# A change to a kernel

A Trainium2 kernel in raw Bass. Each change is traced through the code before it is run; then its result is given, and at the end why.

## The inputs

From the reference program:

~~~python
kernel_name = 'mk_decoder_postln_d1_seqx_r8_f8f59e'
~~~

The reference program's inputs, by name, type and shape:

~~~text
x: float32 [16, 100, 128]
ctx_1024: float32 [16, 1444, 128]
fside_Bx16_0: float32 [16, 16]
L0_attn_g_norm: float32 [128]
L0_attn_w_qkv: float32 [128, 384]
L0_attn_b_qkv: float32 [384]
L0_attn_w_proj: float32 [128, 128]
L0_attn_b_proj: float32 [128]
L0_xattn_ln1_w: float32 [128]
L0_xattn_ln1_b: float32 [128]
L0_xattn_ln2_w: float32 [128]
L0_xattn_ln2_b: float32 [128]
L0_xattn_Wq: float32 [128, 1024]
L0_xattn_Wkv: float32 [128, 2048]
L0_xattn_Wout: float32 [1024, 128]
L0_ffn_w_q: float32 [128, 2048]
L0_ffn_bn_gamma: float32 [2048]
L0_ffn_bn_beta: float32 [2048]
L0_ffn_keys: float32 [8, 32, 2, 128]
L0_ffn_down_embed: float32 [1024, 128]
L0_ffn_up_embed: float32 [1024, 128]
~~~

## The kernel

This version passes the check below. Parts that the changes do not touch are left out, as marked.

~~~python
from contextlib import ExitStack
import concourse.bass as bass
from concourse import mybir
F32 = mybir.dt.float32
F16 = mybir.dt.float16
BF16 = mybir.dt.bfloat16
U32 = mybir.dt.uint32
ALU = mybir.AluOpType
ACT = mybir.ActivationFunctionType
AX_X = mybir.AxisListType.X
P = 128
B, S, D = 16, 100, 128
NT = B * S
G = 4
NG = B // G
T = 1444
TF = T // P
TR = T - TF * P
NTILE = TF + 1
H, DH = 16, 64
HQ = H * S
PW = NTILE * P
# ... lines 23 to 26 left out
ATT_SCALE = LN3 / float(D) ** 0.5
# ... lines 28 to 32 left out
def front(nc, a, m, ps):
    with ExitStack() as ctx:
        def sb(name, shape, dt=F32):
            return ctx.enter_context(nc.sbuf_tensor(name, shape, dt))
# ... lines 37 to 59 left out
        var2, rstd2, shift2 = (sb(n, [S, NG, 2, G]) for n in ("var2", "rstd2", "shift2"))
        wk_t, wq_t, wv_t, wout = (sb(n, [DH, H, D]) for n in ("wk_t", "wq_t", "wv_t", "wout"))
        wk_d, ksum = sb("wk_d", [D, H, DH]), sb("ksum", [D, H])
        prod = sb("prod", [D, H, D])
# ... lines 64 to 66 left out
        cx = m["context"]
        w2h, sc1, kb, x1 = m["w2h"], m["sc1"], m["kb"], m["x1"]
        qa_hi, qa_lo, ln_hi, ln_lo = m["qa_hi"], m["qa_lo"], m["ln_hi"], m["ln_lo"]
        ld_x = [sem(f"ld_x{c}") for c in range(NG)]
# ... lines 71 to 81 left out
        prod_ps, prod_done, qa_ps, qa_hi_done, qa_lo_done = (sem(n) for n in ("prod_ps", "prod_done", "qa_ps", "qa_hi_done", "qa_lo_done"))
        wvo_ps, wvo_done, w2_ps = sem("wvo_ps"), sem("wvo_done"), sem("w2_ps")
        ksum_done, kb_ps, kbar_done = sem("ksum_done"), sem("kb_ps"), sem("kbar_done")
        block = ctx.enter_context(nc.Block())
        def bank(k, parts, shape):
            names = " ".join("abc"[: len(shape)])
            n = 1
            for s in shape:
                n *= s
            v = ps[0:parts, k, 0:n]
            if len(shape) == 1:
                return v
            return v.rearrange(f"p ({names}) -> p {names}", **dict(zip("abc", shape)))
        def of(c):
            return slice(c * G, (c + 1) * G)
# ... lines 97 to 100 left out
        first, second = Batch(None, 0), Batch(None, 1)
# ... lines 102 to 104 left out
        def _(sp):
            def tokens_in(c):
                sp.dma_start(x_tok[:, of(c), :], a["x"].rearrange("b s d -> s b d")[:, of(c), :]).then_inc(ld_x[c], 16)
# ... lines 108 to 113 left out
            context_load(sp, cx, a, first)
# ... lines 115 to 119 left out
            sp.dma_start(wv_t[:, :, :], a["wv_t"]).then_inc(ld_v, 16)
            sp.dma_start(wout[:, :, :], a["wout_t"]).then_inc(ld_v, 16)
            context_load(sp, cx, a, second)
            sp.dma_start(side[:, :, :].rearrange("p b h -> p (b h)"),
                         a["fside_Bx16_0"].rearrange("b h -> (b h)").rearrange("(a n) -> a n", a=1).to_broadcast([D, B * H])).then_inc(ld_side, 16)
            context_turned(sp, cx, first, 0)
            context_turned(sp, cx, first, 1)
        @block.gpsimd
        def _(pool):
            def tokens_rstd(c):
                pool.wait_ge(square_chain, 3 * c + 3)
                pool.tensor_tensor(out=rr[:, of(c)], in0=ms[:, of(c)], in1=nhalf[0:S, 0:G], op=ALU.pow).then_inc(rr_done, 1)
            def norm_rstd(c):
                pool.wait_ge(stats_chain, 4 * c + 4)
                pool.tensor_tensor(out=rstd2[:, c, :, :].rearrange("s r b -> s (r b)"), in0=var2[:, c, :, :].rearrange("s r b -> s (r b)"),
                                   in1=nhalf[0:S, 0:2 * G], op=ALU.pow).then_inc(rstd_done, 1)
# ... lines 136 to 140 left out
            context_init(pool, cx)
# ... lines 142 to 144 left out
            for c in range(NG):
                tokens_rstd(c)
            pool.wait_ge(const_chain, 3)
            pool.wait_ge(ld_w, LD_W)
            pool.tensor_scalar(fold_k[:, :], ident[:, :], w1_col[:, 0:1], None, ALU.mult).then_inc(fold_done, 1)
            pool.wait_ge(fold_done, 1)
            pool.tensor_scalar(fold_k[0:1, 1:D], w1_col[0:1, 0:1].to_broadcast([1, D - 1]), -1.0, None, ALU.mult).then_inc(fold_done, 1)
            pool.memset(fold_k[:, 0:1], 0.0).then_inc(fold_done, 1)
            pool.wait_ge(fold_done, 3)
            pool.tensor_copy(fold_v[:, :], fold_k[:, :]).then_inc(fold_done, 1)
# ... lines 155 to 166 stand in the diff
                act.wait_ge(rr_done, c + 1)
                for b in range(c * G, (c + 1) * G):
                    ins = act.activation(xr[:, b, :], x_tok[:, b, :], ACT.Identity, scale=rr[:, b:b + 1])
                ins.then_inc(xr_done, 1)
            def hT_out(c):
                act.wait_ge(hT_ps, c + 1)
                act.activation(hT[:, tok(c)], bank(c, D, (G * S,)), ACT.Identity, scale=g_col[:, 0:1]).then_inc(hT_done, 1)
            def v_out(c):
                act.wait_ge(v_ps, c + 1)
                act.activation(v_sb[:, of(c), :], bank(c, S, (G, D)), ACT.Copy).then_inc(v_done, 1)
            def exponents(c):
                act.wait_ge(max_chain, 2 * c + 2)
                for j in range(G):
                    b = c * G + j
                    act.activation(prob[:, b, :], bank(c, S, (G, S))[:, j, :], ACT.Exp, bias=nb[:, b:b + 1],
                                   scale=ATT_SCALE, accum_out=rs[:, b:b + 1]).then_inc(exp_done, 1)
            def probT_out(c):
                act.wait_ge(pT_ps, c + 1)
                act.activation(probT[:, of(c), :], bank(c, S, (G, S)), ACT.Copy).then_inc(pT_done, 1)
            def oT_out(c):
                act.wait_ge(o_ps, c + 1)
                act.activation(oT[:, tok(c)], bank(c, D, (G * S,)), ACT.Identity, bias=b_qkv[:, 2:3]).then_inc(o_done, 1)
            def twice_normed(c):
                act.wait_ge(shift_done, c + 1)
                for j in range(G):
                    ins = act.activation(xn[:, c * G + j, :], z[:, c * G + j, :], ACT.Identity,
                                         bias=shift2[:, c, 1, j:j + 1], scale=rstd2[:, c, 1, j:j + 1])
                ins.then_inc(xn_done, 1)
            def once_normed(c):
                for j in range(G):
                    act.activation(x1[:, c * G + j, :], z[:, c * G + j, :], ACT.Identity,
                                   bias=shift2[:, c, 0, j:j + 1], scale=rstd2[:, c, 0, j:j + 1])
            def queries_hi(c):
                act.wait_ge(ln_done, c + 1)
                act.activation(ln_hi[:, tok(c)], lnT[:, tok(c)], ACT.Copy).then_inc(ln_split, 1)
            def prod_out(k):
                act.wait_ge(prod_ps, k + 1)
                act.activation(prod[:, of(k), :], bank(4 + k, D, (4, D)), ACT.Copy).then_inc(prod_done, 1)
            def qa_hi_out(k):
                act.wait_ge(qa_ps, k + 1)
                act.activation(qa_hi[:, of(k), :], bank(4 + k, D, (4, D)), ACT.Copy, scale=QA).then_inc(qa_hi_done, 1)
            for c in range(NG):
                tokens_scaled(c)
                if c == 0:
                    act.wait_ge(ld_w, LD_W)
# ... lines 212 to 253 stand in the diff
            for k in range(NG):
                act.wait_ge(w2_ps, k + 1)
                act.activation(w2h[:, of(k), 0:D], bank(4 + k, D, (4, D)), ACT.Copy)
        @block.vector
        def _(dve):
            def squares(c):
                dve.wait_ge(ld_x[c], 16)
                if c:
                    dve.wait_ge(square_chain, 3 * c)
                dve.tensor_tensor(out=sq[:, :, :], in0=x_tok[:, of(c), :], in1=x_tok[:, of(c), :], op=ALU.mult).then_inc(square_chain, 1)
                dve.wait_ge(square_chain, 3 * c + 1)
                dve.tensor_reduce(ms[:, of(c)], sq[:, :, :], AX_X, ALU.add).then_inc(square_chain, 1)
                dve.wait_ge(square_chain, 3 * c + 2)
                dve.tensor_scalar(ms[:, of(c)], ms[:, of(c)], 1.0 / D, EPS_RMS, ALU.mult, ALU.add).then_inc(square_chain, 1)
            def doubled(c):
                dve.scalar_tensor_tensor(out=z[:, of(c), :], in0=x_tok[:, of(c), :], scalar=2.0, in1=wide(bp_row[:, :], G),
                                         op0=ALU.mult, op1=ALU.add).then_inc(x2b_done, 1)
            def rotated(c, n):
                dst = (qT, kT)[n]
                dve.wait_ge(qk_ps, 2 * c + n + 1)
                if c or n:
                    dve.wait_ge(qk_done, 2 * c + n)
                dve.scalar_tensor_tensor(out=rot_a[:, :, :], in0=bank(4 + 2 * n, D, (G, S)), scalar=b_qkv[:, n:n + 1],
                                         in1=wide(cos_t, G), op0=ALU.add, op1=ALU.mult).then_inc(rot_done, 1)
                dve.scalar_tensor_tensor(out=rot_b[:, :, :], in0=bank(5 + 2 * n, D, (G, S)), scalar=b_swap[:, n:n + 1],
                                         in1=wide(sin_t, G), op0=ALU.add, op1=ALU.mult).then_inc(rot_done, 1)
                dve.wait_ge(rot_done, 4 * c + 2 * n + 2)
                dve.tensor_tensor(out=dst[:, tok(c)].rearrange("d (a s) -> d a s", a=G),
                                  in0=rot_a[:, :, :], in1=rot_b[:, :, :], op=ALU.add).then_inc(qk_done, 1)
            def maxima(c):
                dve.wait_ge(sc_ps, c + 1)
                dve.tensor_reduce(mx[:, of(c)], bank(c, S, (G, S)), AX_X, ALU.max).then_inc(max_chain, 1)
                dve.wait_ge(max_chain, 2 * c + 1)
                dve.tensor_scalar(nb[:, of(c)], mx[:, of(c)], -ATT_SCALE, None, ALU.mult).then_inc(max_chain, 1)
            def weights(c):
                dve.wait_ge(exp_done, (c + 1) * G)
                dve.reciprocal(rc[:, of(c)], rs[:, of(c)]).then_inc(prob_chain, 1)
                dve.wait_ge(prob_chain, 2 * c + 1)
                dve.tensor_tensor(out=prob[:, of(c), :], in0=prob[:, of(c), :],
                                  in1=rc[:, of(c)].rearrange("s (b a) -> s b a", a=1).to_broadcast([S, G, S]),
                                  op=ALU.mult).then_inc(prob_chain, 1)
            def stats(c):
                dve.wait_ge(y_ps, c + 1)
                dve.wait_ge(x2b_done, c + 1)
                dve.tensor_tensor(out=z[:, of(c), :], in0=bank(c, S, (G, D)), in1=z[:, of(c), :], op=ALU.add).then_inc(stats_chain, 1)
                dve.wait_ge(stats_chain, 4 * c + 1)
                for j in range(G):
                    ins = dve.bn_stats(bst[:, c * G + j, :], z[:, c * G + j, :])
                ins.then_inc(stats_chain, 1)
                dve.wait_ge(stats_chain, 4 * c + 2)
                for j in range(G):
                    ins = dve.bn_aggr(mv[:, c * G + j, :], bst[:, c * G + j, :])
                ins.then_inc(stats_chain, 1)
                dve.wait_ge(stats_chain, 4 * c + 3)
                dve.tensor_scalar(var2[:, c, 0, :], mv[:, of(c), 1], EPS, None, ALU.add)
                dve.tensor_scalar(var2[:, c, 1, :], mv[:, of(c), 1], 1.0 + EPS, EPS * EPS, ALU.mult, ALU.add).then_inc(stats_chain, 1)
            def shifts(c):
                dve.wait_ge(rstd_done, c + 1)
                for r in range(2):
                    ins = dve.scalar_tensor_tensor(out=shift2[:, c, r, :], in0=mv[:, of(c), 0], scalar=-1.0, in1=rstd2[:, c, r, :],
                                                   op0=ALU.mult, op1=ALU.mult)
                ins.then_inc(shift_done, 1)
            def queries_out(c):
                dve.wait_ge(ln_ps, c + 1)
                dve.tensor_scalar(lnT[:, tok(c)], bank(c, D, (G * S,)), w2_col[:, 0:1], b2_col[:, 0:1],
                                  ALU.mult, ALU.add).then_inc(ln_done, 1)
            def queries_lo(c):
                dve.wait_ge(ln_split, c + 1)
                dve.tensor_tensor(out=ln_lo[:, tok(c)], in0=lnT[:, tok(c)], in1=ln_hi[:, tok(c)], op=ALU.subtract)
            def qa_lo_out(k):
                dve.wait_ge(qa_hi_done, k + 1)
                dve.scalar_tensor_tensor(out=qa_lo[:, of(k), :], in0=bank(4 + k, D, (4, D)), scalar=QA, in1=qa_hi[:, of(k), :],
                                         op0=ALU.mult, op1=ALU.subtract).then_inc(qa_lo_done, 1)
# ... lines 327 to 331 left out
            rotated(0, 0)
            rotated(0, 1)
            dve.wait_ge(ld_late, LD_LATE)
            doubled(0)
            doubled(1)
            dve.wait_ge(cx.init_done, 3)
            for part in range(4):
                context_stats(dve, cx, first, part)
# ... lines 340 to 386 stand in the diff
            dve.tensor_tensor(out=kb[:, :, :], in0=side[:, :, :],
                              in1=kbar[:, :].rearrange("d (a h) -> d a h", a=1).to_broadcast([D, B, H]), op=ALU.mult)
        @block.tensor
        def _(pe):
            def turned_x(c):
                pe.wait_ge(xr_done, c + 1)
                for j in range(G):
                    last = pe.transpose(bank(c, D, (G, S))[:, j, :], xr[:, c * G + j, :], ident[0:S, 0:S])
                last.then_inc(hT_ps, 1)
            def queries_keys(c, n):
                pe.wait_ge(hT_done, c + 1)
                if c:
                    pe.wait_ge(qk_done, 2 * (c - 1) + n + 1)
                pe.matmul(bank(4 + 2 * n, D, (G * S,)), w_qkv[:, n * D:(n + 1) * D], hT[:, tok(c)], start=True, stop=True)
                pe.matmul(bank(5 + 2 * n, D, (G * S,)), w_swap[:, n * D:(n + 1) * D], hT[:, tok(c)], start=True, stop=True).then_inc(qk_ps, 1)
            def values(c):
                pe.wait_ge(hT_done, c + 1)
                for j in range(G):
                    b = c * G + j
                    last = pe.matmul(bank(c, S, (G, D))[:, j, :], hT[:, b * S:(b + 1) * S], w_qkv[:, 2 * D:3 * D], start=True, stop=True)
                last.then_inc(v_ps, 1)
            def scores(c):
                pe.wait_ge(qk_done, 2 * (c + 1))
                pe.wait_ge(v_done, c + 1)
                for j in range(G):
                    bs = slice((c * G + j) * S, (c * G + j + 1) * S)
                    last = pe.matmul(bank(c, S, (G, S))[:, j, :], qT[:, bs], kT[:, bs], start=True, stop=True)
                last.then_inc(sc_ps, 1)
            def prob_turned(c):
                pe.wait_ge(prob_chain, 2 * c + 2)
                for j in range(G):
                    last = pe.transpose(bank(c, S, (G, S))[:, j, :], prob[:, c * G + j, :], ident[0:S, 0:S])
                last.then_inc(pT_ps, 1)
            def weighted(c):
                pe.wait_ge(pT_done, c + 1)
                for j in range(G):
                    b = c * G + j
                    last = pe.matmul(bank(c, D, (G, S))[:, j, :], v_sb[:, b, :], probT[:, b, :], start=True, stop=True)
                last.then_inc(o_ps, 1)
            def projected(c):
                pe.wait_ge(o_done, c + 1)
                for j in range(G):
                    b = c * G + j
                    last = pe.matmul(bank(c, S, (G, D))[:, j, :], oT[:, b * S:(b + 1) * S], w_proj[:, :], start=True, stop=True)
                last.then_inc(y_ps, 1)
            def ln_turned(c):
                pe.wait_ge(xn_done, c + 1)
                for j in range(G):
                    last = pe.transpose(bank(c, D, (G, S))[:, j, :], xn[:, c * G + j, :], ident[0:S, 0:S])
                last.then_inc(ln_ps, 1)
            def keys_with_queries(k):
                pe.wait_ge(qk_done, 2 * NG - 1 if k < 2 else 2 * NG)
                for j in range(4):
                    h = 4 * k + j
                    last = pe.matmul(bank(4 + k, D, (4, D))[:, j, :], wk_t[:, h, :], wq_t[:, h, :], start=True, stop=True)
                last.then_inc(prod_ps, 1)
            def keys_folded(k):
                pe.wait_ge(prod_done, k + 1)
# ... lines 445 to 450 stand in the diff
            queries_keys(0, 0)
            turned_x(1)
# ... lines 453 to 504 stand in the diff
            pe.wait_ge(wvo_done, NG)
            for k in range(NG):
                pe.matmul(bank(4 + k, D, (4 * D,)), fold_v[:, :], prod[:, of(k), :].rearrange("d h n -> d (h n)"), start=True, stop=True).then_inc(w2_ps, 1)
class Batch:
    def __init__(self, i, off):
        self.i, self.off = i, off
    def val(self, coef, const):
        v = coef * self.off + const
        return v if self.i is None else self.i * (2 * coef) + v
    def next(self, n=1):
        return Batch(self.i, self.off + n)
    def is_last(self):
        return self.i is None and self.off == B - 1
    @property
    def par(self):
        return self.off % 2
    def index(self):
        return self.val(1, 0)
class Context:
    def __init__(self, sb, sem):
        self.raw = [sb(f"raw{i}", [P, NTILE, D]) for i in range(2)]
        self.cst = sb("cst", [P, NTILE, 6])
        self.cmv = [sb(f"cmv{i}", [P, NTILE, 2]) for i in range(2)]
        self.cve = sb("cve", [P, NTILE])
        self.crs = [sb(f"crs{i}", [P, NTILE]) for i in range(2)]
        self.xh = sb("xh", [P, NTILE, D])
        self.xa_hi = [sb(f"xa_hi{i}", [P, NTILE, D], F16) for i in range(2)]
# ... lines 532 to 538 stand in the diff
        self.ctx_ld = [sem(f"ctx_ld{i}") for i in range(2)]
        self.init_done, self.ctx_stat, self.ctx_rstd, self.xh_done = (sem(n) for n in ("init_done", "ctx_stat", "ctx_rstd", "xh_done"))
        self.xa_hi_done, self.xa_lo_done = sem("xa_hi_done"), sem("xa_lo_done")
        self.xa_mix_done, self.rows_done = sem("xa_mix_done"), sem("rows_done")
        self.pv_done = sem("pv_done")
        self.dve_waited = sem("dve_waited")
def context_init(pool, c):
    pool.memset(c.xh[:, :, :], 1.0).then_inc(c.init_done, 1)
    for i in range(2):
        pool.memset(c.cmv[i][:, :, :], 1.0).then_inc(c.init_done, 1)
# ... lines 549 to 553 left out
def context_load(sp, c, a, bt):
    src = a["ctx_1024"][bass.ds(bt.index(), 1), :, :].rearrange("a t d -> (a t) d")
    sp.dma_start(c.raw[bt.par][:, 0:TF, :],
                 src[0:TF * P, :].rearrange("(p j) d -> p j d", j=TF)).then_inc(c.ctx_ld[bt.par], 16)
    for k in range(COPIES):
        sp.dma_start(c.raw[bt.par][k * TR:(k + 1) * TR, TF, :], src[TF * P:T, :]).then_inc(c.ctx_ld[bt.par], 16)
def context_stats(dve, c, bt, part):
    if part == 0:
        dve.wait_ge(c.ctx_ld[bt.par], bt.val(8 * (1 + COPIES), 16 * (1 + COPIES) - 8 * (1 + COPIES) * bt.par))
        if bt.off >= 2:
            dve.wait_ge(c.xh_done, bt.val(1, -1))
            dve.wait_ge(c.ctx_rstd, bt.val(1, 0))
    if part < 3:
        for n in range(4 * part, 4 * part + 4):
            r = rows_of(n)
            ins = dve.bn_stats(c.cst[0:r, n, :], c.raw[bt.par][0:r, n, :])
        if part == 2:
            ins.then_inc(c.ctx_stat, 1)
    else:
        dve.wait_ge(c.ctx_stat, bt.val(3, 1))
        dve.sem_inc(c.dve_waited, 1)
        for n in range(NTILE):
            r = rows_of(n)
            ins = dve.bn_aggr(c.cmv[bt.par][0:r, n, :], c.cst[0:r, n, :])
        ins.then_inc(c.ctx_stat, 1)
        dve.wait_ge(c.ctx_stat, bt.val(3, 2))
        if bt.off >= 1:
            dve.wait_ge(c.ctx_rstd, bt.val(1, 0))
        dve.tensor_scalar(c.cve[:, :], c.cmv[bt.par][:, :, 1], EPS, None, ALU.add).then_inc(c.ctx_stat, 1)
def context_rstd(pool, c, nhalf, bt):
    pool.wait_ge(c.ctx_stat, bt.val(3, 3))
    if bt.off >= 2:
        pool.wait_ge(c.xh_done, bt.val(1, -1))
    pool.tensor_tensor(out=c.crs[bt.par][:, :], in0=c.cve[:, :], in1=nhalf[:, 0:NTILE], op=ALU.pow).then_inc(c.ctx_rstd, 1)
def context_norm(dve, c, bt, part):
    if part == 0:
        dve.wait_ge(c.ctx_rstd, bt.val(1, 1))
        if bt.off >= 1:
            dve.wait_ge(c.xa_lo_done, bt.val(1, 0))
            dve.wait_ge(c.xa_mix_done, bt.val(1, 0))
    for n in range(4 * part, 4 * part + 4):
        r = rows_of(n)
        ins = dve.tensor_scalar(c.xh[0:r, n, 1:D], c.raw[bt.par][0:r, n, 1:D], c.cmv[bt.par][0:r, n, 0:1],
                                c.crs[bt.par][0:r, n:n + 1], ALU.subtract, ALU.mult)
    if part == 2:
# ... lines 599 to 616 stand in the diff
    sp.dma_start_transpose(dst[bt.par][:, :].rearrange("d (n q) -> d n q", q=P),
                           src[bt.par][:, :, :].rearrange("q n d -> q (n d)")).then_inc(c.xT_ld, 16)
def context_hi(act, c, bt):
    act.wait_ge(c.xh_done, bt.val(1, 1))
    if bt.off >= 2:
        act.wait_ge(c.pv_done, NM * (bt.off - 1))
    act.activation(c.xa_hi[bt.par][:, :, :], c.xh[:, :, :], ACT.Copy).then_inc(c.xa_hi_done, 1)
def context_mix(dve, c, bt):
    dve.wait_ge(c.xa_hi_done, bt.val(1, 1))
    if bt.off >= 2:
        dve.wait_ge(c.pv_done, NM * (bt.off - 1))
    dve.scalar_tensor_tensor(out=c.xa_mix[bt.par][:, :], in0=c.xa_hi[bt.par][:, TF, :], scalar=c.lo_rows[:, 0:1],
                             in1=c.xh[:, TF, :], op0=ALU.mult, op1=ALU.add).then_inc(c.xa_mix_done, 1)
def context_lo(pool, c, bt):
    pool.wait_ge(c.xa_hi_done, bt.val(1, 1))
    if bt.off >= 2:
        pool.wait_ge(c.pv_done, NM * (bt.off - 1))
    pool.tensor_tensor(out=c.xa_lo[bt.par][:, :, :], in0=c.xh[:, :, :], in1=c.xa_hi[bt.par][:, :, :],
                       op=ALU.subtract).then_inc(c.xa_lo_done, 1)
# ... lines 636 to 639 left out
E_BUF, P_BUF, N_BUF = 2, 3, 4
# ... lines 641 to 682 left out
def cross(nc, a, m, ps):
    with ExitStack() as ctx:
        def sb(name, shape, dt=F32):
            return ctx.enter_context(nc.sbuf_tensor(name, shape, dt))
# ... lines 687 to 695 left out
        nmax, bias = sb("nmax", [P, N_BUF]), sb("bias", [P, N_BUF])
# ... lines 697 to 703 left out
        cx = m["context"]
        xa_mix, xT_hi, xT_lo, xT_ld = cx.xa_mix, cx.xT_hi, cx.xT_lo, cx.xT_ld
        xa_hi, xa_lo, xh_done, xa_hi_done, xa_lo_done, pv_done, dve_waited = (
            cx.xa_hi, cx.xa_lo, cx.xh_done, cx.xa_hi_done, cx.xa_lo_done, cx.pv_done, cx.dve_waited)
# ... lines 708 to 723 left out
        def _(sp):
            def turn_context(b, half):
                if b >= 2:
                    sp.wait_ge(s_rdy, NM * (b - 1))
                context_turned(sp, cx, Batch(None, b), half)
# ... lines 729 to 741 left out
            sp.wait_ge(xh_done, 1)
            context_load(sp, cx, a, Batch(None, 2))
            sp.wait_ge(pad_done, P_BUF)
            for t in range(ALL_TILES):
# ... lines 746 to 748 left out
                if i == 0 and b + 3 < B:
                    sp.wait_ge(xh_done, b + 2)
                    context_load(sp, cx, a, Batch(None, b + 3))
# ... lines 752 to 756 left out
        def _(pool):
# ... lines 758 to 762 left out
            def queries_lo(b, g):
                cols = slice(g * 4 * S, (g + 1) * 4 * S)
                pool.wait_ge(q_hi_done, 4 * b + g + 1)
                if b >= 2:
                    pool.wait_ge(s_rdy, NM * (b - 1))
                pool.tensor_tensor(out=q_lo[b % 2][:, cols], in0=q32[:, cols], in1=q_hi[b % 2][:, cols],
                                   op=ALU.subtract).then_inc(q_lo_done, 1)
# ... lines 770 to 787 left out
            queries_lo(0, 0)
            for t in range(ALL_TILES + DRAIN):
# ... lines 790 to 795 left out
                for kind, of, g in jobs_of(t):
                    if kind == "q":
                        queries_lo(of, g)
                    elif g == len(Y_SLOTS) - 1:
                        y_rstd_pow(of)
# ... lines 801 to 804 left out
                if i == 8 and b + 2 < B:
                    context_rstd(pool, cx, nhalf, Batch(None, b + 2))
                if i in NORM_SLOTS and b + 2 < B:
                    context_norm(pool, cx, Batch(None, b + 2), NORM_SLOTS.index(i))
                if i == 5 and more:
                    context_lo(pool, cx, Batch(None, b + 1))
        @block.scalar
        def _(act):
            def exponent(t):
# ... lines 814 to 818 left out
                act.activation(e32[t % E_BUF][rows, :], score_banks(t)[rows, 0:T], ACT.Exp,
                               bias=bias[rows, t % N_BUF:t % N_BUF + 1]).then_inc(e_done, 1)
            def high_half(t):
# ... lines 822 to 825 left out
                act.activation(p[t % P_BUF][rows, 0:TF * P], e32[t % E_BUF][rows, 0:TF * P], ACT.Copy).then_inc(hi_done, 1)
# ... lines 827 to 829 left out
                act.activation(p[t % P_BUF][rows, TF * P:TF * P + 2 * TR].rearrange("q (c k) -> q c k", c=2),
                               e32[t % E_BUF][rows, TF * P:T].rearrange("q (c k) -> q c k", c=1).to_broadcast([n, 2, TR]),
                               ACT.Copy).then_inc(again_hi, 1)
            def take_values(t):
# ... lines 834 to 838 left out
                act.activation(uT[:, cols], ps[:, 6, 0:cols.stop - cols.start], ACT.Copy).then_inc(u_done, 1)
            def take_queries(b, g):
# ... lines 841 to 844 left out
                for j in range(4):
                    h = 4 * g + j
                    ins = act.activation(q32[:, h * S:(h + 1) * S], job_bank[:, j * S:(j + 1) * S], ACT.Identity,
                                         bias=kb_cur[:, h:h + 1], scale=sc_cur[:, h:h + 1])
                ins.then_inc(q_taken, 1)
            def queries_hi(b, g):
                cols = slice(g * 4 * S, (g + 1) * 4 * S)
                if b >= 2:
                    act.wait_ge(s_rdy, NM * (b - 1))
                act.wait_ge(q_taken, 4 * b + g + 1)
# ... lines 855 to 861 stand in the diff
                if 0 <= v < ALL_TILES and group_end(v):
                    take_values(v)
                if t < ALL_TILES:
                    exponent(t)
                asked = [j for j in jobs_of(t) if j[0] == "q"]
                for _, of, g in asked:
                    take_queries(of, g)
                if t < ALL_TILES:
                    high_half(t)
                for _, of, g in asked:
                    queries_hi(of, g)
                if i == 4 and b + 1 < B:
                    context_hi(act, cx, Batch(None, b + 1))
        @block.vector
        def _(dve):
            def maximum(t):
# ... lines 878 to 883 left out
                dve.tensor_scalar(bias[rows, k:k + 1], nmax[rows, k:k + 1], HEADROOM, None, ALU.add).then_inc(bias_done, 1)
# ... lines 885 to 912 left out
                    dve.wait_ge(y_taken, len(Y_SLOTS) * (b + 1))
                    dve.bn_stats(yst[:, :], acc[:, :]).then_inc(y_norm, 1)
                    dve.wait_ge(y_norm, 4 * b + 1)
                    dve.sem_inc(dve_waited, 1)
                    dve.bn_aggr(ymv[:, :], yst[:, :]).then_inc(y_norm, 1)
                    dve.wait_ge(y_norm, 4 * b + 2)
                    dve.tensor_scalar(yve[:, :], ymv[:, 1:2], EPS, None, ALU.add).then_inc(y_norm, 1)
            def layer_norm(b):
                dve.wait_ge(y_rstd, b + 1)
                dve.tensor_scalar(x2[:, b, :], acc[:, :], ymv[:, 0:1], yrs[:, 0:1], ALU.subtract, ALU.mult).then_inc(y_norm, 1)
            for t in range(ALL_TILES + DRAIN):
                b, i = divmod(t, NM)
                if t < ALL_TILES:
                    maximum(t)
                if 0 < t <= ALL_TILES and (t - 1) % NM not in POOL_LO:
                    low_half(t - 1)
                for kind, of, g in jobs_of(t):
                    if kind == "Y":
                        take_heads(of, g)
                if i in STAT_SLOTS and b + 2 < B:
                    context_stats(dve, cx, Batch(None, b + 2), STAT_SLOTS.index(i))
                if i == 6 and b + 1 < B:
                    context_mix(dve, cx, Batch(None, b + 1))
# ... lines 936 to 938 left out
        def _(pe):
# ... lines 940 to 957 left out
            def scores(t):
# ... lines 959 to 974 left out
            def values(t):
# ... lines 976 to 981 left out
                if i == 0:
                    pe.wait_ge(cx.xa_mix_done, b + 1)
# ... lines 984 to 994 left out
            for t in range(ALL_TILES + DRAIN):
                if t < ALL_TILES:
                    scores(t)
# ... lines 998 to 1007 left out
def ffn(nc, a, m, ps, out):
    with ExitStack() as ctx, ExitStack() as early:
        def sb(name, shape, dt=F32, until=ctx):
            return until.enter_context(nc.sbuf_tensor(name, shape, dt))
# ... lines 1012 to 1110 left out
        def _(pool):
# ... lines 1112 to 1141 left out
            def norm_rstd(i):
                nh, w = step_shape(i)
                pool.wait_ge(z_done, 3 * i + 3)
                pool.tensor_tensor(out=frs[0:w, 0:nh], in0=fve[0:w, 0:nh], in1=nhalf[0:w, 0:nh], op=ALU.pow).then_inc(z_rstd, 1)
            for i in range(NSTEP):
# ... lines 1147 to 1149 left out
                if i >= 2:
                    norm_rstd(i - 2)
            norm_rstd(NSTEP - 2)
            norm_rstd(NSTEP - 1)
        @block.scalar
        def _(act):
            def turned_out(k):
                act.wait_ge(x2T_ps, k + 1)
                act.activation(x2T[:, group(k)], ps[:, 7, 0:G * S], ACT.Copy).then_inc(x2T_done, 1)
            turned_out(0)
            act.wait_ge(cov_ps, 1)
            act.activation(cov[:, :], ps[:, 0, 0:D], ACT.Copy, scale=1.0 / NT).then_inc(cov_done, 1)
            def wide_rows(k):
                es = slice(k * P // 4, (k + 1) * P // 4)
                act.activation(iota_w[:, es, :], iota_f[:, es].rearrange("p (e a) -> p e a", a=1).to_broadcast([P, P // 4, P]),
                               ACT.Copy).then_inc(wide_act, 1)
# ... lines 1166 to 1168 left out
            act.activation(sim_c[0:1, :], ps[0:1, 6, :], ACT.Copy).then_inc(simc_hi, 1)
            def first_out(p):
                act.wait_ge(first_ps, p + 1)
                act.activation(simb[:, :, key_half(p), :].rearrange("s a n k -> s a (n k)"),
                               ps[:, 2 * p:2 * p + 2, 0:HALF_SIM], ACT.Copy).then_inc(first_done, 1)
            def weights_out(p):
                act.wait_ge(simw_ps, p + 1)
                act.activation(sim_w[:, sim_half(p)], ps[:, 4 + p, 0:HALF_SIM], ACT.Copy).then_inc(simw_done, 1)
            weights_out(0)
            act.wait_ge(simc_rest, 4)
            act.activation(sim_c[32:33, :], c_part[0:1, 0, :], ACT.Copy)
            act.activation(sim_c[64:65, :], c_part[0:1, 1, :], ACT.Copy).then_inc(simc_done, 1)
# ... lines 1181 to 1183 left out
            for k in range(1, NG):
                turned_out(k)
            wide_rows(3)
            def sims_out(i):
# ... lines 1188 to 1190 left out
                act.activation(simb[0:w, 0:nh, :, :].rearrange("s a n k -> s a (n k)"), ps[0:w, 0:nh, :], ACT.Copy).then_inc(sim_done, 1)
# ... lines 1192 to 1199 left out
            def picks(i):
                nh, w = step_shape(i)
                act.wait_ge(pick, 7 * i + 1)
                act.activation(idxw[0:w, 0:nh * NB, :, :],
                               idxf[0:w, 0:nh, :, :].rearrange("s a n (j c) -> s (a n) j c", c=1).to_broadcast([w, nh * NB, K8, K8]),
                               ACT.Copy).then_inc(wide_idx, 1)
            def last_norm(i):
# ... lines 1207 to 1210 left out
                for hf in range(nh):
                    ins = act.activation(ost[0:w, hf, :], ps[0:w, 7, hf * D:(hf + 1) * D], ACT.Identity,
                                         bias=fnm[0:w, hf:hf + 1], scale=frs[0:w, hf:hf + 1])
                ins.then_inc(o_done, 1)
            for i in range(NSTEP):
# ... lines 1216 to 1229 left out
                act.activation(rT[0:j, 0:w], ps[0:j, 4, 0:w], ACT.Copy).then_inc(selT_done, 1)
                act.activation(cT[0:j, 0:w], ps[0:j, 4, P:P + w], ACT.Identity, bias=off8[0:j, 0:1]).then_inc(selT_done, 1)
                act.activation(w_hi[0:j, 0:w], ps[0:j, 4, 2 * P:2 * P + w], ACT.Copy).then_inc(selT_done, 1)
# ... lines 1233 to 1235 left out
        def _(dve):
            dve.tensor_tensor(out=total[:, :], in0=x2sum[:, :], in1=x2[:, B - 1, :], op=ALU.add).then_inc(total_done, 1)
            dve.wait_ge(mean_ps, 1)
            for k in range(NG):
# ... lines 1240 to 1302 left out
            def norm_stats(i, part):
                nh, w = step_shape(i)
                if part == 0:
# ... lines 1306 to 1308 left out
                elif part == 1:
# ... lines 1310 to 1324 left out
            def step(i):
# ... lines 1326 to 1360 left out
                if i == 0:
                    for k in range(1, NG):
# ... lines 1363 to 1459 left out
        def _(pe):
# ... lines 1461 to 1508 left out
            def sims(i):
                nh, w = step_shape(i)
                if i == 1:
                    pe.wait_ge(xcT_done, NG)
# ... lines 1513 to 1578 left out
def decoder(nc, a, out):
    with ExitStack() as whole, ExitStack() as part:
        def sb(name, shape, dt=F32, until=whole):
            return until.enter_context(nc.sbuf_tensor(name, shape, dt))
# ... lines 1583 to 1593 left out
        m["context"] = Context(lambda name, shape, dt=F32: sb(name, shape, dt, part), lambda name: whole.enter_context(nc.semaphore(name)))
# ... lines 1595 to 1636 left out
~~~

## The check

Each version is built for the chip and then run in the instruction-level simulator with its race detector on. The run must end, and the outputs must be finite and agree with the reference within bounds. A version can fail by a data race, a semaphore race, a deadlock, NaN or inf, wrong values, a read of memory that it has not written, or a refusal by the build. The simulator fills memory that was never written with NaN and refuses most reads of bytes that still belong to an earlier tile.

## Change 1, to the kernel above

~~~diff
--- before.py
+++ after.py
@@ -155,12 +155,12 @@
             pool.wait_ge(fold_done, 4)
             pool.tensor_copy(fold_v[:, 0:1], b1_col[:, 0:1]).then_inc(fold_done, 1)
             context_rstd(pool, cx, nhalf, first)
+            context_lo(pool, cx, first)
             norm_rstd(0)
-            context_lo(pool, cx, first)
             norm_rstd(1)
             norm_rstd(2)
+            norm_rstd(3)
             context_rstd(pool, cx, nhalf, second)
-            norm_rstd(3)
         @block.scalar
         def _(act):
             def tokens_scaled(c):
@@ -212,42 +212,47 @@
                 hT_out(c)
             v_out(0)
             exponents(0)
+            v_out(1)
             probT_out(0)
-            v_out(1)
             oT_out(0)
-            context_norm_act(act, cx, first)
+            context_norm_act(act, cx, first, 0)
             exponents(1)
+            context_norm_act(act, cx, first, 1)
+            v_out(2)
+            probT_out(1)
+            oT_out(1)
+            context_norm_act(act, cx, first, 2)
+            exponents(2)
+            context_hi(act, cx, first)
+            v_out(3)
+            probT_out(2)
+            oT_out(2)
             twice_normed(0)
-            context_hi(act, cx, first)
-            probT_out(1)
-            v_out(2)
-            oT_out(1)
+            exponents(3)
             once_normed(0)
-            exponents(2)
-            twice_normed(1)
-            queries_hi(0)
-            probT_out(2)
-            v_out(3)
-            oT_out(2)
-            once_normed(1)
-            exponents(3)
             prod_out(0)
             prod_out(1)
-            twice_normed(2)
-            queries_hi(1)
             probT_out(3)
+            queries_hi(0)
+            twice_normed(1)
             prod_out(2)
             oT_out(3)
             prod_out(3)
-            for k in range(NG):
-                qa_hi_out(k)
+            once_normed(1)
+            qa_hi_out(0)
+            qa_hi_out(1)
+            queries_hi(1)
+            twice_normed(2)
+            qa_hi_out(2)
+            qa_hi_out(3)
+            act.wait_ge(wvo_ps, 1)
+            act.activation(prod[:, of(0), :], bank(4, D, (4, D)), ACT.Copy).then_inc(wvo_done, 1)
             queries_hi(2)
             twice_normed(3)
-            for k in range(2):
-                act.wait_ge(wvo_ps, k + 1)
-                act.activation(prod[:, of(k), :], bank(4 + k, D, (4, D)), ACT.Copy).then_inc(wvo_done, 1)
+            act.wait_ge(wvo_ps, 2)
+            act.activation(prod[:, of(1), :], bank(5, D, (4, D)), ACT.Copy).then_inc(wvo_done, 1)
+            once_normed(2)
             queries_hi(3)
-            once_normed(2)
             once_normed(3)
             act.wait_ge(kb_ps, 1)
             act.activation(kbar[:, :], bank(0, D, (H,)), ACT.Copy, scale=DH ** -0.5).then_inc(kbar_done, 1)
@@ -340,47 +345,48 @@
             maxima(0)
             rotated(1, 0)
             weights(0)
+            rotated(1, 1)
             context_shift(dve, cx, first)
-            rotated(1, 1)
             doubled(2)
             doubled(3)
-            stats(0)
             maxima(1)
             rotated(2, 0)
-            shifts(0)
             weights(1)
             rotated(2, 1)
-            queries_out(0)
-            stats(1)
+            stats(0)
             maxima(2)
             rotated(3, 0)
-            shifts(1)
             weights(2)
             rotated(3, 1)
+            shifts(0)
+            stats(1)
+            maxima(3)
+            context_mix(dve, cx, first)
+            queries_out(0)
+            weights(3)
+            shifts(1)
+            stats(2)
             queries_lo(0)
             queries_out(1)
-            context_mix(dve, cx, first)
-            stats(2)
-            maxima(3)
             dve.wait_ge(ld_k, LD_K)
             dve.tensor_reduce(ksum[:, :], wk_d[:, :, :], AX_X, ALU.add).then_inc(ksum_done, 1)
             shifts(2)
-            weights(3)
+            qa_lo_out(0)
             queries_lo(1)
+            stats(3)
+            qa_lo_out(1)
             queries_out(2)
-            stats(3)
+            qa_lo_out(2)
+            shifts(3)
+            qa_lo_out(3)
+            queries_lo(2)
             for part in range(4):
                 context_stats(dve, cx, second, part)
-            for k in range(NG):
-                qa_lo_out(k)
-            shifts(3)
-            queries_lo(2)
             for k in range(2, NG):
                 dve.wait_ge(wvo_ps, k + 1)
                 dve.tensor_copy(prod[:, of(k), :], bank(4 + k, D, (4, D))).then_inc(wvo_done, 1)
             queries_out(3)
             queries_lo(3)
-            context_shift(dve, cx, second)
             dve.wait_ge(ld_side, 16)
             dve.tensor_scalar(sc1[:, :, :], side[:, :, :], 1.0, 1.0 / QA_SCALE, ALU.add, ALU.mult)
             dve.wait_ge(kbar_done, 1)
@@ -445,6 +451,11 @@
                 for j in range(4):
                     last = pe.matmul(bank(4 + k, D, (4, D))[:, j, :], prod[:, 4 * k + j, :], fold_k[:, :], start=True, stop=True)
                 last.then_inc(qa_ps, 1)
+            def values_with_out(k):
+                pe.wait_ge(qa_lo_done, k + 1)
+                for j in range(4):
+                    last = pe.matmul(bank(4 + k, D, (4, D))[:, j, :], wv_t[:, 4 * k + j, :], wout[:, 4 * k + j, :], start=True, stop=True)
+                last.then_inc(wvo_ps, 1)
             pe.wait_ge(const_chain, 3)
             turned_x(0)
             pe.wait_ge(ld_w, LD_W)
@@ -453,52 +464,49 @@
             queries_keys(0, 1)
             turned_x(2)
             values(0)
+            turned_x(3)
             queries_keys(1, 0)
-            turned_x(3)
             scores(0)
             queries_keys(1, 1)
             values(1)
             prob_turned(0)
+            queries_keys(2, 0)
             weighted(0)
-            queries_keys(2, 0)
+            scores(1)
             pe.wait_ge(ld_late, LD_LATE)
             projected(0)
-            scores(1)
             queries_keys(2, 1)
             values(2)
             prob_turned(1)
-            ln_turned(0)
+            queries_keys(3, 0)
             weighted(1)
-            queries_keys(3, 0)
+            scores(2)
             projected(1)
-            scores(2)
             queries_keys(3, 1)
             values(3)
             prob_turned(2)
-            ln_turned(1)
-            weighted(2)
             pe.wait_ge(ld_k, LD_K)
             keys_with_queries(0)
-            projected(2)
+            weighted(2)
             scores(3)
             keys_with_queries(1)
+            projected(2)
+            ln_turned(0)
             keys_with_queries(2)
+            prob_turned(3)
             keys_with_queries(3)
-            prob_turned(3)
-            ln_turned(2)
+            weighted(3)
+            ln_turned(1)
             pe.wait_ge(fold_done, 5)
             keys_folded(0)
-            weighted(3)
+            projected(3)
             keys_folded(1)
             keys_folded(2)
-            projected(3)
             keys_folded(3)
+            ln_turned(2)
             pe.wait_ge(ld_v, LD_V)
             for k in range(NG):
-                pe.wait_ge(qa_lo_done, k + 1)
-                for j in range(4):
-                    last = pe.matmul(bank(4 + k, D, (4, D))[:, j, :], wv_t[:, 4 * k + j, :], wout[:, 4 * k + j, :], start=True, stop=True)
-                last.then_inc(wvo_ps, 1)
+                values_with_out(k)
             ln_turned(3)
             pe.wait_ge(ksum_done, 1)
             pe.matmul(bank(0, D, (H,)), fold_k[:, :], ksum[:, :], start=True, stop=True).then_inc(kb_ps, 1)
@@ -532,7 +540,7 @@
         self.xa_lo = [sb(f"xa_lo{i}", [P, NTILE, D], F16) for i in range(2)]
         self.xa_mix = [sb(f"xa_mix{i}", [P, D], F16) for i in range(2)]
         self.lo_rows = sb("lo_rows", [P, 1])
-        self.crn = [sb(f"crn{i}", [P, NTILE]) for i in range(2)]
+        self.crn = sb("crn", [P, NTILE])
         self.xT_hi = [sb(f"xT_hi{i}", [D, PW], F16) for i in range(2)]
         self.xT_lo = [sb(f"xT_lo{i}", [D, PW], F16) for i in range(2)]
         self.crn_done, self.xT_ld = sem("crn_done"), sem("xT_ld")
@@ -599,18 +607,17 @@
         ins.then_inc(c.xh_done, 1)
 def context_shift(dve, c, bt):
     dve.wait_ge(c.ctx_rstd, bt.val(1, 1))
-    dve.scalar_tensor_tensor(out=c.crn[bt.par][:, :], in0=c.cmv[bt.par][:, :, 0], scalar=-1.0, in1=c.crs[bt.par][:, :],
+    dve.scalar_tensor_tensor(out=c.crn[:, :], in0=c.cmv[bt.par][:, :, 0], scalar=-1.0, in1=c.crs[bt.par][:, :],
                              op0=ALU.mult, op1=ALU.mult).then_inc(c.crn_done, 1)
-def context_norm_act(act, c, bt):
-    act.wait_ge(c.crn_done, bt.val(1, 1))
-    if bt.off >= 1:
-        act.wait_ge(c.xa_lo_done, bt.val(1, 0))
-        act.wait_ge(c.xa_mix_done, bt.val(1, 0))
-    for n in range(NTILE):
+def context_norm_act(act, c, bt, part):
+    if part == 0:
+        act.wait_ge(c.crn_done, bt.val(1, 1))
+    for n in range(4 * part, 4 * part + 4):
         r = rows_of(n)
         ins = act.activation(c.xh[0:r, n, 1:D], c.raw[bt.par][0:r, n, 1:D], ACT.Identity,
-                             bias=c.crn[bt.par][0:r, n:n + 1], scale=c.crs[bt.par][0:r, n:n + 1])
-    ins.then_inc(c.xh_done, 1)
+                             bias=c.crn[0:r, n:n + 1], scale=c.crs[bt.par][0:r, n:n + 1])
+    if part == 2:
+        ins.then_inc(c.xh_done, 1)
 def context_turned(sp, c, bt, half):
     sp.wait_ge((c.xa_hi_done, c.xa_lo_done)[half], bt.val(1, 1))
     dst, src = ((c.xT_hi, c.xa_hi), (c.xT_lo, c.xa_lo))[half]
@@ -855,7 +862,6 @@
                 act.activation(q_hi[b % 2][:, cols], q32[:, cols], ACT.Copy).then_inc(q_hi_done, 1)
             take_queries(0, 0)
             queries_hi(0, 0)
-            context_norm_act(act, cx, Batch(None, 1))
             for t in range(ALL_TILES + DRAIN):
                 b, i = divmod(t, NM)
                 v = t - LAG
~~~

### Trace

1. Diff inventory.
- Pool, front: `context_lo(first)` now precedes `norm_rstd(0)`, and `norm_rstd(3)` now precedes `context_rstd(second)`. Semaphores: `xa_lo_done`, `rstd_done`, `ctx_rstd`.
- ACT, front: reordered. `context_norm_act(first)` is split into three parts, and the `wvo_ps` waits are written out for banks 4 and 5.
- DVE, front: reordered. `context_shift(dve, cx, second)` is removed.
- PE, front: `values_with_out` is made a function, and the order of banks 0-7 work changes.
- `Context`: `crn` goes from two buffers to one `[P, NTILE]`.
- `context_shift` and `context_norm_act`: use the single `crn`. The norm takes `part`, its `bt.off >= 1` waits are gone, and `xh_done` is incremented at part 2.
- ACT, cross: `context_norm_act(act, cx, Batch(None, 1))` before the loop is removed.

2. Pool moves. `context_lo(first)` waits `xa_hi_done` 1. That comes from ACT `context_hi(first)`, which sits after `exponents(2)` and before `twice_normed(0)`. Could `norm_rstd(0)` behind it lock ACT? ACT reaches `context_hi` needing `max_chain` 6, `o_ps` 2, `pT_ps` 2 and `crn_done` 1. On DVE, `stats(0)` precedes `maxima(2)` but needs only `y_ps` 1, and `shifts(0)`, the first use of `rstd_done`, comes after `maxima(2)`, `weights(2)` and `rotated(3, 1)`. There is no cycle, because nothing before `context_hi` asks for `rstd_done`.

3. ACT norm parts. Parts 0, 1 and 2 cover n = 0..3, 4..7 and 8..11. T = 1444 gives TF = 11 and NTILE = 12, so all 12 tiles are covered. `xh_done` rises once, on n = 11. ACT is strict FIFO, and `context_hi` also waits `xh_done` 1, so the read of `xh` is closed by that wait.

4. `v_out(1)` before `probT_out(0)`: it waits `v_ps` 2. PE reaches `values(1)` after `scores(0)` and `queries_keys(1, 1)`. The latter needs `qk_done` 2 and was reachable earlier too. `prob_turned(0)` follows on PE and needs DVE `weights(0)`, which needs `exp_done` 4. `exponents(0)` precedes `v_out(1)` on ACT. The chain moves.

5. Middle of the front. PE order is `weighted(2)`, `scores(3)`, `keys_with_queries(1)`, `projected(2)`, `ln_turned(0)`, `keys_with_queries(2)`, `prob_turned(3)`. `ln_turned(0)` needs `xn_done` 1, hence `shift_done` 1 and `rstd_done` 1, all reachable by step 2. DVE `queries_out(0)` needs `ln_ps` 1, and it precedes `weights(3)`, which `prob_turned(3)` awaits. PE issues `ln_turned(0)` first, so the order agrees. `maxima(3)` needs `sc_ps` 4, already issued. ACT `prod_out(0)` and `prod_out(1)` before `probT_out(3)` need `prod_ps` 2, which PE gives earlier.

6. Tail of the front. `ln_turned(1)` needs `twice_normed(1)`, behind `queries_hi(0)` (`ln_done` 1) and `shift_done` 2; DVE gives `shifts(1)` after `weights(3)`. `ln_turned(2)` needs `twice_normed(2)`, behind `qa_hi_out(1)` (`qa_ps` 2, issued by `keys_folded(1)`) and `queries_hi(1)` (`ln_done` 2). DVE `shifts(2)` precedes `qa_lo_out(0)`, and `queries_out(2)` (`ln_ps` 3) comes after `stats(3)` (`y_ps` 4), whose `projected(3)` precedes `ln_turned(2)`. ACT `wvo_ps` 1 needs `qa_lo_done` 1, available. `values_with_out(2)` and `(3)` need `qa_lo_out(2)` and `(3)`. The latter follows DVE `shifts(3)`, which wants `rstd_done` 4 from `norm_rstd(3)`; that pool call needs only `stats_chain` 16. Moving it ahead of `context_rstd(second)` is what lets this run, since the second batch's statistics now follow on DVE. No cycle.

7. Bank conflicts. Does `values_with_out(k)` write bank 4+k under a reader? It waits `qa_lo_done` k+1, and `qa_lo_out` waits `qa_hi_done`, so both readers have finished. The write to `prod[:, of(0), :]` waits `wvo_ps` 1, issued after `keys_folded(0)`; PE matmuls complete in program order. `keys_folded(k)` waits `prod_done`. `ln_turned(c)` waits `xn_done`, after `stats(c)` has read bank c.

8. Single `crn`. It is written only by `context_shift(first)` and read only by `context_norm_act(first)` behind `crn_done` 1. Its second user is removed, so one buffer is enough, and the allocation shrinks.

9. Who now normalises batch 1? Removed: `context_shift(second)` and `context_norm_act(Batch(None, 1))`. The latter carried the second increment of `xh_done`. The remaining writer is cross Pool: `if i in NORM_SLOTS and b + 2 < B: context_norm(pool, cx, Batch(None, b + 2), ...)`, whose smallest batch is 2. Could an unseen line normalise batch 1? The earlier version already incremented `xh_done` for batch 1 on ACT; a hidden second increment would have satisfied waits a batch early, and no hunk adds one. The hunk offsets (+5, +6, +11, +8, +7) match the printed additions and removals.

10. Follow cross at b = 0.
- ACT at i = 4: `context_hi(Batch(None, 1))` waits `xh_done` >= `val(1, 1)` = 2. The value is 1 from the front.
- Pool at i = 5: `context_lo(Batch 1)` waits `xa_hi_done` >= 2, which only that ACT instruction can supply.
- Pool `context_norm(Batch 2)` part 0 waits `xa_lo_done` >= `val(1, 0)` = 2. That needs `context_lo(Batch 1)`. It also waits `xa_mix_done` >= 2, from DVE `context_mix(Batch 1)` at i = 6, which waits `xa_hi_done` 2.
- So the next possible `xh_done` increment needs `xa_lo_done` 2, which needs `xa_hi_done` 2, which needs `xh_done` 2. This is a closed cycle, wherever NORM_SLOTS falls.
- SP waits `xh_done` 2 before loading batch 3, and PE `values` for b = 1 waits `xa_mix_done` 2. Both also stall.

11. Could wrong data or a race show first? Before the stall only batch 0's `xh` is consumed. `xh` is not read for batch 1, since every reader waits. The front orderings closed in steps 2-7.

12. Ranking: the missing batch 1 normalisation leaves `xh_done` at 1 on every schedule, so ACT stops at tile 4 of batch 0 in cross, with Pool and DVE behind it. No race was found ahead of it. The forecast is a hang.

Verdict before the run: it deadlocks (chance of passing: 3 in 100).

### Result

The version deadlocked.

~~~text
DeadlockException: Deadlock detected!
simulate(): machine quiescent with 40 timeline(s) still parked — deadlock:
  core 0 I-2279: parked on SemWait { wait: SyncWait { sync_type: semaphore, id: 175, ant_name: Some("hi_done"), wait_mode: sem_ge_imm, wait_value: Some(5), wait_reg: None }, receive_overhead_ns: 8 }
  core 0 I-3244: parked on SemWait { wait: SyncWait { sync_type: semaphore, id: 180, ant_name: Some("pT_hi_ld1"), wait_mode: sem_ge_imm, wait_value: Some(16), wait_reg: None }, receive_overhead_ns: 4 }
  core 0 I-5910: parked on SemWait { wait: SyncWait { sync_type: semaphore, id: 171, ant_name: Some("s_rdy"), wait_mode: sem_ge_imm, wait_value: Some(7), wait_reg: None }, receive_overhead_ns: 11 }
  core 0 I-861: parked on SemWait { wait: SyncWait { sync_type: semaphore, id: 107, ant_name: Some("xh_done"), wait_mode: sem_ge_imm, wait_value: Some(2), wait_reg: None }, receive_overhead_ns: 0 }
  core 0 I-9125: parked on SemWait { wait: SyncWait { sync_type: semaphore, id: 180, ant_name: Some("pT_hi_ld1"), wait_mode: sem_ge_imm, wait_value: Some(16), wait_reg: None }, receive_overhead_ns: 29 }
[cut]
~~~

## Trying a fix

Step 10 of the trace found this fault. Instruction I-861 waits for `xh_done` 2, the count step 9 leaves without a producer; the `hi_done`, `pT_hi_ld1` and `s_rdy` waits are likely downstream. The message is cut. Pool's existing `context_norm` can supply batch 1 without `crn`.

~~~diff
--- before.py
+++ after.py
@@ -794,4 +794,6 @@
                 pool.memset(p[k][:, T + 2 * TR:(TF + 1) * P], 0.0).then_inc(pad_done, 1)
             queries_lo(0, 0)
+            for part in range(3):
+                context_norm(pool, cx, Batch(None, 1), part)
             for t in range(ALL_TILES + DRAIN):
                 b, i = divmod(t, NM)
~~~

The three parts cover twelve tiles and raise `xh_done` once, to 2. Their waits need `ctx_rstd` 2, `xa_lo_done` 1 and `xa_mix_done` 1, all supplied in the front, so no cycle opens. Buffer reuse follows the path of later batches, and no space is added. Pool now shares the write of `xh` that ACT made; the waits order it. The main risk is a value fault in the reordered front that the hang hid. Chance of passing: 88 in 100.

The patched version passed the check.

The run confirms that batch 1's normalisation was the missing work; the patched version was not run on a chip. This cures the fault. The single `crn` and the other parts of the change stay. Pool now issues all three parts before its tile loop. By the printed waits the same calls could also stand on DVE in the front, where `context_shift(dve, cx, second)` was removed, after `context_stats` of `second` (not run).

## Why change 1 failed

The deciding rule is the code's own: a wait whose only remaining increment lies behind that same wait never ends. Before the change, ACT's call for batch 1 ahead of its tile loop gave that increment from outside the cycle. The Trainium skill's page "Debugging Trainium Hangs" lists unsatisfiable semaphore waits as a cause, so a chip would hang too (not run).

The trace in hindsight. Steps 9 and 10 decided it. Step 2 is false in "needs only `y_ps` 1": `stats(0)` also waits `x2b_done` 1, already given by `doubled(0)` on DVE.

Step 12 says "ACT stops at tile 4 of batch 0 in cross, with Pool and DVE behind it". With step 10 that places the stop at `context_hi`, which is false. A parked `hi_done` 5 means `high_half(4)`, issued before `context_hi`, had not finished. SP likely stalled first, at a wait that step 10 listed only as a follower; the lines between are left out.

The result settles step 9's doubt about an unseen batch 1 normaliser. The front orderings of steps 2 to 7 stand in the patched version too, which passed the check.

To carry over. When a hand-over call between two phases is deleted, count each semaphore it incremented against every later wait, and find who now does that batch's work before the steady loop starts at a later batch.
